# Prologue rework: filter solve kept as negated coefficients in one table, output constants folded in earlier, first weighted sign plane moved to the Scalar engine

A Trainium2 kernel in raw Bass, reviewed for correctness before it was run.

## The reference

~~~python
import numpy as np
import jax
import jax.numpy as jnp
def _softmax(x, axis=-1):
    return jax.nn.softmax(x, axis=axis)
def _gelu(x):
    return jax.nn.gelu(x, approximate=True)
def _silu(x):
    return jax.nn.silu(x)
def _sigmoid(x):
    return jax.nn.sigmoid(x)
def _layernorm(x, axis=-1, eps=1e-05):
    m = jnp.mean(x, axis=axis, keepdims=True)
    v = jnp.var(x, axis=axis, keepdims=True)
    return (x - m) / jnp.sqrt(v + eps)
def _scatter_add(tgt, idx, src, axis=0):
    return tgt.at[idx].add(src)
def _segment_sum(src, seg, n):
    return jax.ops.segment_sum(src, seg, n)
kernel_name = 'mk_conv_preact_d1_conv_nhwc128_r4_3df941'
def setup_inputs(seed: int=0):
    np.random.seed(seed)
    _w = jnp.asarray
    def _rec_inputs():
        import jax
        import jax.numpy as jnp
        _gk = jax.random.key(seed)
        x = -0.0003957 + 1 * jax.random.normal(jax.random.fold_in(_gk, 1), (32, 56, 56, 32), jnp.float32)
        return x
    x = _rec_inputs()
    def _L0_conv_setup():
        import jax, jax.numpy as jnp
        import numpy as np
        M_FILTERS = 5
        key = jax.random.key(seed)
        ks = jax.random.split(key, 5)
        X = jax.random.normal(ks[0], (32, 56, 56, 32), dtype=jnp.float32)
        W = jax.random.normal(ks[1], (3, 3, 32, 32), dtype=jnp.float32) * 0.1
        beta = jax.random.normal(ks[2], (3,), dtype=jnp.float32)
        v = jax.random.normal(ks[3], (3,), dtype=jnp.float32) * 0.1
        bias = jax.random.normal(ks[4], (3,), dtype=jnp.float32) * 0.1
        return {'X': X, 'W': W, 'beta': beta, 'v': v, 'bias': bias, 'stride': 1}
    _L0_conv_all = _L0_conv_setup()
    _L0_conv_in = {k: v for k, v in _L0_conv_all.items() if k in ('W', 'beta', 'v', 'bias')}
    del _L0_conv_all
    return {'x': x, 'L0_conv_W': _L0_conv_in['W'], 'L0_conv_beta': _L0_conv_in['beta'], 'L0_conv_v': _L0_conv_in['v'], 'L0_conv_bias': _L0_conv_in['bias']}
def reference(x, L0_conv_W, L0_conv_beta, L0_conv_v, L0_conv_bias):
    import jax
    import jax.numpy as jnp
    def _L0_conv_ref(X, W, beta, v, bias, stride):
        import jax, jax.numpy as jnp
        import numpy as np
        M_FILTERS = 5
        M = M_FILTERS
        N = beta.shape[0]
        mean = jnp.mean(W)
        std = jnp.sqrt(jnp.var(W))
        us = jnp.asarray([-1.0 + i * 2.0 / (M - 1) for i in range(M)], dtype=W.dtype)
        B = jnp.sign(W[None] - mean + us[:, None, None, None, None] * std)
        Bf = B.reshape(M, -1).T
        wf = W.reshape(-1)
        alpha = jnp.linalg.solve(Bf.T @ Bf, Bf.T @ wf)
        W_eff = jnp.einsum('m,mhwio->hwio', alpha, B)
        sum_alpha = jnp.sum(alpha)
        def conv(A):
            return jax.lax.conv_general_dilated(A, W_eff, window_strides=(stride, stride), padding='SAME', dimension_numbers=('NHWC', 'HWIO', 'NHWC'))
        out = jnp.zeros(conv(jnp.zeros_like(X)).shape, dtype=X.dtype)
        for n in range(N):
            An = jnp.sign(jnp.clip(X + v[n], 0.0, 1.0) - 0.5)
            out = out + beta[n] * (conv(An) + sum_alpha * bias[n])
        return out
    def _gn(v, G=32, eps=1e-05):
        B_, H_, W_, C_ = v.shape
        g = v.reshape(B_, H_, W_, G, C_ // G)
        m = jnp.mean(g, axis=(1, 2, 4), keepdims=True)
        s = jnp.var(g, axis=(1, 2, 4), keepdims=True)
        return ((g - m) / jnp.sqrt(s + eps)).reshape(v.shape)
    def _ln_c(v, eps=1e-06):
        m = jnp.mean(v, axis=-1, keepdims=True)
        s = jnp.var(v, axis=-1, keepdims=True)
        return (v - m) / jnp.sqrt(s + eps)
    def _ln_t(v, eps=1e-05):
        m = jnp.mean(v, axis=-1, keepdims=True)
        s = jnp.var(v, axis=-1, keepdims=True)
        return (v - m) / jnp.sqrt(s + eps)
    def _to_tokens(v):
        B_, H_, W_, C_ = v.shape
        return v.reshape(B_, H_ * W_, C_)
    def _from_tokens(t, like):
        return t.reshape(like.shape)
    x = x + _L0_conv_ref(_gn(x), L0_conv_W, L0_conv_beta, L0_conv_v, L0_conv_bias, 1)
    return x
_drawn_inputs = setup_inputs
def setup_inputs(seed=0):
    import zlib
    import numpy as np
    out = dict(_drawn_inputs(seed))
    spreads = {}
    factors = {'L0_conv_bias': 34.0}
    for name, (base, spread) in spreads.items():
        noise = np.random.default_rng([zlib.crc32(name.encode()), seed]).standard_normal(out[name].shape)
        drawn = base * np.exp(spread * noise) if base else spread * noise
        out[name] = jnp.asarray(drawn.astype(out[name].dtype))
    for name, factor in factors.items():
        out[name] = (out[name] * factor).astype(out[name].dtype)
    return out
~~~

## The kernel before

This version passed the check below.

~~~python
from contextlib import ExitStack
import concourse.bass as bass
from concourse import mybir
FP32 = mybir.dt.float32
FP16 = mybir.dt.float16
ALU = mybir.AluOpType
ACT = mybir.ActivationFunctionType
AX = mybir.AxisListType
IMAGES, H, W, C = 32, 56, 56, 32
TAPS = 3
N_ACT = 3
M_FIL = 5
PAIRS = IMAGES // 2
ROWS = 2 * H
G = 4
BLOCKS = W // G
POS = BLOCKS * ROWS
HP = H + 2
BLK = 2 * HP
CHUNKS = 4
CB = [4, 4, 4, 2]
CO = [4, 4, 4, 3]
BANK = 512
UNROLL = 4
AHEAD = 3
GRID = 2.0 ** 9
LO_SCALE = 2.0 ** 10
W_SCALE = 2.0 ** 10
ROUND = 1.5 * 2.0 ** 23
GN_EPS = 1e-5
GC = C // 2
GP = GC * (M_FIL + 1)
def preact_conv_kernel(nc, x, w, beta, v, bias, out):
    ctx = ExitStack()
    with ctx:
        def sb(name, shape, dt=FP32):
            return ctx.enter_context(nc.sbuf_tensor(name, shape, dt))
        def ps(name, shape):
            return ctx.enter_context(nc.psum_tensor(name, shape, FP32))
        def sem(name):
            return ctx.enter_context(nc.semaphore(name))
        x_nat = [sb(f"x_nat{i}", [ROWS, W * C]) for i in range(UNROLL)]
        y_nat = [sb(f"y_nat{i}", [ROWS, W * C]) for i in range(2)]
        x_ch = [sb(f"x_ch{i}", [128, 2, BLOCKS, H]) for i in range(2)]
        signs = [sb(f"signs{i}", [128, N_ACT, BLOCKS, 2, H], FP16) for i in range(2)]
        part1 = sb("part1", [128, POS], FP16)
        part2 = sb("part2", [128, POS], FP16)
        part3 = sb("part3", [128, POS], FP16)
        part4 = sb("part4", [128, POS], FP16)
        half_hi = sb("half_hi", [128, POS], FP16)
        s_even = [sb(f"s_even{i}", [128, 2, BLOCKS * BLK], FP16) for i in range(2)]
        s_odd = [sb(f"s_odd{i}", [128, 2, (BLOCKS + 1) * BLK], FP16) for i in range(2)]
        y_ch = [sb(f"y_ch{i}", [128, 4 * ROWS]) for i in range(2)]
        raw_stats = [sb(f"raw_stats{i}", [128, 2, 2, 6]) for i in range(2)]
        lane_stats = [sb(f"lane_stats{i}", [128, 2, 3]) for i in range(2)]
        spread_stats = [sb(f"spread_stats{i}", [128, G, 6]) for i in range(2)]
        moments = [sb(f"moments{i}", [128, 2, 2]) for i in range(2)]
        var_eps = sb("var_eps", [128, 2])
        root = sb("root", [128, 2])
        inv_root = sb("inv_root", [128, 2])
        twice_dev = sb("twice_dev", [128, 2])
        neg_thr = [sb(f"neg_thr{i}", [128, N_ACT, 2]) for i in range(2)]
        ident = sb("ident", [128, 128])
        own_group = sb("own_group", [128, G])
        same_ch = sb("same_ch", [128, G, C])
        same_ch_row = sb("same_ch_row", [128, C])
        wait_carrier = sb("wait_carrier", [128, 2, 2])
        dve_carrier = sb("dve_carrier", [128, 1])
        opening = sb("opening", [128, 8])
        ones = sb("ones", [128, 128])
        eps_col = sb("eps_col", [128, 1])
        params = sb("params", [128, 3, N_ACT])
        beta_bias = sb("beta_bias", [128, N_ACT])
        magn = sb("magn", [128, N_ACT])
        pick = sb("pick", [128, 2, N_ACT])
        order = sb("order", [128, 2, N_ACT])
        tmp = sb("tmp", [128, 9, N_ACT])
        ratio_hi = sb("ratio_hi", [128, 2])
        ratio_lo = sb("ratio_lo", [128, 2])
        w_raw = sb("w_raw", [128, TAPS, 2, C])
        filt = sb("filt", [128, TAPS, 2, C, M_FIL + 1])
        gram_prod = sb("gram_prod", [GP, M_FIL + 1, GC])
        w_stat = sb("w_stat", [128, 16])
        w_bias = sb("w_bias", [128, M_FIL])
        gram_lane = sb("gram_lane", [GP, M_FIL + 1])
        gram_spread = sb("gram_spread", [GP, M_FIL, M_FIL + 1])
        own_filter = sb("own_filter", [GP, M_FIL])
        same_col = sb("same_col", [GP, GC])
        gram = sb("gram", [128, M_FIL, M_FIL + 1])
        outer = sb("outer", [128, M_FIL, M_FIL + 1])
        neg_row = sb("neg_row", [128, M_FIL, M_FIL + 1])
        alpha = sb("alpha", [128, M_FIL])
        inv = sb("inv", [128, M_FIL])
        size = sb("size", [128, 3])
        w_eff = sb("w_eff", [128, TAPS, 2, C])
        w_mm = sb("w_mm", [128, 3, TAPS, 2, C], FP16)
        y_scale = sb("y_scale", [128, 1])
        y_const = sb("y_const", [128, 1])
        x_ps = [ps(f"x_ps{i}", [128, BANK]) for i in range(2)]
        conv_ps = [ps(f"conv_ps{i}", [128, BANK]) for i in range(2)]
        y_ps = [ps(f"y_ps{i}", [128, BANK]) for i in range(2)]
        stat_ps = ps("stat_ps", [128, BANK])
        w_ps = ps("w_ps", [128, BANK])
        x_loaded = [[sem(f"x_{half}_loaded{i}") for i in range(UNROLL)] for half in ("left", "right")]
        x_transposed = sem("x_transposed")
        x_copied = [sem(f"x_copied{i}") for i in range(2)]
        lanes_ready = sem("lanes_ready")
        gathered = sem("gathered")
        moments_ready = sem("moments_ready")
        root_ready = sem("root_ready")
        thr_ready = sem("thr_ready")
        signed = sem("signed")
        hi_made, lo_made = sem("hi_made"), sem("lo_made")
        shifted_hi = [sem(f"shifted_hi{i}") for i in range(2)]
        shifted_lo = [sem(f"shifted_lo{i}") for i in range(2)]
        conv_done = sem("conv_done")
        y_scaled = [sem(f"y_scaled{i}") for i in range(2)]
        y_transposed = sem("y_transposed")
        y_added = [sem(f"y_added{i}") for i in range(2)]
        y_stored = [sem(f"y_stored{i}") for i in range(2)]
        last_stored = sem("last_stored")
        ident_zero, ident_ready = sem("ident_zero"), sem("ident_ready")
        same_ch_ready = sem("same_ch_ready")
        pads_ready = sem("pads_ready")
        order_ready = sem("order_ready")
        ratios_ready = sem("ratios_ready")
        divisor_ready, inverse_ready = sem("divisor_ready"), sem("inverse_ready")
        pool_vec = sem("pool_vec")
        params_loaded = sem("params_loaded")
        bias_loaded = sem("bias_loaded")
        w_loaded = sem("w_loaded")
        consts_ready = sem("consts_ready")
        w_lane_stats = sem("w_lane_stats")
        w_summed = sem("w_summed")
        w_var_ready = sem("w_var_ready")
        w_root_ready = sem("w_root_ready")
        w_bias_ready = sem("w_bias_ready")
        w_signed = sem("w_signed")
        w_copied = sem("w_copied")
        corners_zero = sem("corners_zero")
        gram_made = sem("gram_made")
        gram_lanes = sem("gram_lanes")
        gram_summed = sem("gram_summed")
        w_ready = sem("w_ready")
        out_terms_ready = sem("out_terms_ready")
        vec = sem("vec")
        lo_parts = sem("lo_parts")
        x_pairs = x.rearrange("(n a) h w c -> n (a h) (w c)", a=2)
        out_pairs = out.rearrange("(n a) h w c -> n (a h) (w c)", a=2)
        OPEN = 1
        def place(j, k, depth):
            return k % depth, (UNROLL // depth) * j + k // depth
        def stages(k0):
            return dict(load=k0 + UNROLL < PAIRS and k0 >= 0, bring=k0 + AHEAD < PAIRS,
                        stats=0 <= k0 + 2 < PAIRS, weigh=0 <= k0 + 1 < PAIRS, conv=k0 >= 0)
        WARM = 10
        HALF = C * 31
        HALVES = [slice(0, HALF), slice(HALF, W * C)]
        LAST = C * 47
        LOOP = 3
        FULL = dict(load=True, bring=True, stats=True, weigh=True, conv=True)
        def main_steps(eng, step):
            with eng.Fori(0, LOOP) as j:
                for k in range(UNROLL):
                    step(j, k, **FULL)
            for k in range(UNROLL):
                step(LOOP, k, **stages(UNROLL * LOOP + k))
        def load_filter(eng, o):
            eng.dma_start(w_raw[C * o:C * (o + TAPS), :, o, :], w.rearrange("a k i o -> (k i) a o"))\
                .then_inc(w_loaded, 16)
        block = ctx.enter_context(nc.Block())
        @block.sync
        def _(sp):
            def load_x(j, k, half):
                s, _ = place(j, k, UNROLL)
                sp.dma_start(x_nat[s][:, HALVES[half]], x_pairs[4 * j + k][:, HALVES[half]])\
                    .then_inc(x_loaded[half][s], 16)
            load_filter(sp, 0)
            load_x(0, 0, 0)
            load_x(0, 0, 1)
            sp.dma_start(params[:, 1, :], v.partition_broadcast(128)).then_inc(params_loaded, 16)
            for k in range(1, UNROLL):
                load_x(0, k, 0)
                load_x(0, k, 1)
            sp.dma_start(params[:, 2, :], bias.partition_broadcast(128)).then_inc(bias_loaded, 16)
            def step(j, k, load, bring, stats, weigh, conv):
                if weigh:
                    b, uses = place(j, k + 1, 2)
                    for part, made, shifted in ((0, hi_made, shifted_hi), (1, lo_made, shifted_lo)):
                        sp.wait_ge(made, 4 * j + k + 2)
                        sp.dma_start(s_odd[b][0:64, part, BLK:], s_even[b][64:128, part, :])\
                            .then_inc(shifted[b], 16)
                        sp.dma_start(s_odd[b][64:128, part, 0:BLOCKS * BLK], s_even[b][0:64, part, :])\
                            .then_inc(shifted[b], 16)
                if conv:
                    last_pair = isinstance(j, int) and 4 * j + k == PAIRS - 1
                    b, uses = place(j, k, 2)
                    for half, cols in enumerate(HALVES):
                        if last_pair and half == 1:
                            sp.wait_ge(y_added[0], OPEN + 2 * (4 * j + k) + half + 1)
                            sp.dma_start(out_pairs[4 * j + k][:, HALF:LAST], y_nat[b][:, HALF:LAST])\
                                .then_inc(last_stored, 16)
                            cols = slice(LAST, W * C)
                        sp.wait_ge(y_added[1], OPEN + 2 * (4 * j + k) + half + 1)
                        if load:
                            load_x(j, k + UNROLL, half)
                        sp.dma_start(out_pairs[4 * j + k][:, cols], y_nat[b][:, cols]).then_inc(y_stored[b], 16)
            step(0, -1, **stages(-1))
            main_steps(sp, step)
            for b in range(2):
                sp.wait_ge(y_stored[b], 16 * (OPEN + PAIRS))
            sp.wait_ge(last_stored, 16)
        @block.gpsimd
        def _(pool):
            pool.memset(ident[:], 0.0).then_inc(ident_zero, 1)
            pool.wait_ge(ident_zero, 1)
            pool.affine_select(out=ident[:], in_=ident[:], compare_op=ALU.not_equal, fill=1.0, base=0,
                               pattern=[[-1, 128]], channel_multiplier=1).then_inc(ident_ready, 1)
            tt, ts = nc.gpsimd.tensor_tensor, nc.gpsimd.tensor_scalar
            done = {"n": 0}
            def mark(ins):
                ins.then_inc(pool_vec, 1)
                done["n"] += 1
            def link(ins):
                mark(ins)
                pool.wait_ge(pool_vec, done["n"])
            def order_beta():
                pool.wait_ge(params_loaded, 32)
                mark(nc.gpsimd.tensor_copy(tmp[:, 1, :], params[:, 0, :]))
                mark(ts(tmp[:, 2, :], params[:, 1, :], 0.5, 0.5, ALU.subtract, ALU.mult))
                for n in range(N_ACT):
                    link(ts(magn[:, n:n + 1], params[:, 0, n:n + 1], -1.0, params[:, 0, n:n + 1], ALU.mult, ALU.max))
                mark(ts(tmp[:, 0, 1:2], magn[:, 1:2], magn[:, 2:3], 1.0, ALU.is_ge, ALU.mult))
                mark(ts(tmp[:, 0, 0:1], magn[:, 0:1], magn[:, 1:2], 1.0, ALU.is_ge, ALU.mult))
                link(ts(tmp[:, 0, 2:3], magn[:, 0:1], magn[:, 2:3], 1.0, ALU.is_ge, ALU.mult))
                link(tt(pick[:, 0, 0:1], tmp[:, 0, 0:1], tmp[:, 0, 2:3], ALU.mult))
                link(ts(pick[:, 1, 0:1], pick[:, 0, 0:1], -1.0, 1.0, ALU.mult, ALU.add))
                link(tt(pick[:, 0, 1:2], tmp[:, 0, 1:2], pick[:, 1, 0:1], ALU.mult))
                link(tt(pick[:, 0, 2:3], pick[:, 1, 0:1], pick[:, 0, 1:2], ALU.subtract))
                link(ts(pick[:, 1, 1:3], pick[:, 0, 1:3], -1.0, 1.0, ALU.mult, ALU.add))
                src = tmp[:, 1:3, :]
                mark(tt(tmp[:, 3:5, :], src, pick[:, 0:1, :].broadcast_to([128, 2, N_ACT]), ALU.mult))
                mark(tt(tmp[:, 5:7, 0:2], src[:, :, 1:3], pick[:, 1:2, 1:3].broadcast_to([128, 2, 2]), ALU.mult))
                link(tt(tmp[:, 7:9, 0:2], src[:, :, 0:1].broadcast_to([128, 2, 2]),
                        pick[:, 0:1, 1:3].broadcast_to([128, 2, 2]), ALU.mult))
                tt(order[:, :, 1:3], tmp[:, 5:7, 0:2], tmp[:, 7:9, 0:2], ALU.add).then_inc(order_ready, 1)
                tt(order[:, :, 0:1], tmp[:, 3:5, 0:1], tmp[:, 3:5, 1:2], ALU.add).then_inc(order_ready, 1)
                pool.wait_ge(order_ready, 2)
                tt(order[:, :, 0:1], order[:, :, 0:1], tmp[:, 3:5, 2:3], ALU.add).then_inc(order_ready, 1)
                pool.wait_ge(order_ready, 3)
            def split_ratios():
                link(ts(tmp[:, 5, 0:1], order[:, 0, 0:1], 0.0, 1.0, ALU.is_equal, ALU.mult))
                tt(tmp[:, 5, 1:2], tmp[:, 5, 0:1], order[:, 0, 0:1], ALU.add).then_inc(divisor_ready, 1)
                pool.wait_ge(inverse_ready, 1)
                link(ts(tmp[:, 6, 0:2], order[:, 0, 1:3], tmp[:, 5, 2:3], 1.0, ALU.mult, ALU.mult))
                link(ts(tmp[:, 7, 0:2], tmp[:, 6, 0:2], GRID, ROUND, ALU.mult, ALU.add))
                ts(ratio_hi[:], tmp[:, 7, 0:2], ROUND, 1.0 / GRID, ALU.subtract, ALU.mult).then_inc(ratios_ready, 1)
                pool.wait_ge(ratios_ready, 1)
                tt(ratio_lo[:], tmp[:, 6, 0:2], ratio_hi[:], ALU.subtract).then_inc(ratios_ready, 1)
                pool.wait_ge(ratios_ready, 2)
                ts(ratio_lo[:], ratio_lo[:], LO_SCALE, 1.0, ALU.mult, ALU.mult).then_inc(ratios_ready, 1)
            for i, (s, n) in enumerate([(conv_done, 1), (y_transposed, 1), (y_scaled[0], 1), (y_scaled[1], 1),
                                        (y_added[0], 1), (y_added[1], 1), (y_stored[0], 16), (y_stored[1], 16)]):
                pool.memset(opening[:, i:i + 1], 0.0).then_inc(s, n)
            for b in range(2):
                edge = s_even[b][:].rearrange("p s (r h) -> p (s r) h", h=HP)
                pool.memset(edge[:, :, 0], 0.0).then_inc(pads_ready, 1)
                pool.memset(edge[:, :, HP - 1], 0.0).then_inc(pads_ready, 1)
                pool.memset(s_odd[b][:, :, 0:BLK], 0.0).then_inc(pads_ready, 1)
                pool.memset(s_odd[b][:, :, BLOCKS * BLK:], 0.0).then_inc(pads_ready, 1)
            pool.wait_ge(w_loaded, 32)
            pool.tensor_copy(filt[0:96, :, 0, :, M_FIL], w_raw[0:96, :, 0, :]).then_inc(w_copied, 1)
            order_beta()
            split_ratios()
            pool.wait_ge(ratios_ready, 3)
            pool.wait_ge(w_copied, 1)
            pool.wait_ge(w_signed, M_FIL)
            pool.memset(filt[0:C, :, 1, :, 0:M_FIL], 0.0).then_inc(corners_zero, 1)
            pool.memset(filt[3 * C:4 * C, :, 0, :, 0:M_FIL], 0.0).then_inc(corners_zero, 1)
            pool.wait_ge(corners_zero, 2)
            def step(j, k, load, bring, stats, weigh, conv):
                if not weigh:
                    return
                r = 4 * j + k + 1
                b, _ = place(j, k + 1, 2)
                if conv:
                    pool.wait_ge(lo_made, r)
                    pool.wait_ge(conv_done, OPEN + CHUNKS * (r - 1))
                else:
                    pool.wait_ge(pads_ready, 8)
                for n, part in ((1, part3), (2, part4)):
                    pool.wait_ge(signed, 6 * r + 2 * n)
                    pool.tensor_tensor(wait_carrier[:, n - 1, :], ratio_lo[:], ratio_lo[:], ALU.add)
                    pool.tensor_scalar(part[:], signs[b][:, n].rearrange("p i a h -> p (i a h)"),
                                       ratio_lo[:, n - 1:n], 1.0, ALU.mult, ALU.mult).then_inc(lo_parts, 1)
                pool.wait_ge(lo_parts, 2 * (r + 1))
                pool.tensor_tensor(s_even[b][:, 1, :].rearrange("p (r h) -> p r h", h=HP)[:, :, 1:1 + H],
                                   part3[:].rearrange("p (r h) -> p r h", h=H),
                                   part4[:].rearrange("p (r h) -> p r h", h=H), ALU.add).then_inc(lo_made, 1)
            step(0, -1, **stages(-1))
            main_steps(pool, step)
        @block.scalar
        def _(act):
            load_filter(act, 1)
            act.dma_start(params[:, 0, :], beta.partition_broadcast(128)).then_inc(params_loaded, 16)
            def copy_in(j, k, c):
                q = k + AHEAD
                b, _ = place(j, q, 2)
                if c == 0 and not (isinstance(j, int) and 4 * j + q < 2):
                    act.wait_ge(signed, 6 * (4 * j + q - 1))
                act.wait_ge(x_transposed, CHUNKS * (4 * j + q) + c + 1)
                n = CB[c]
                act.activation(x_ch[b][:, :, 4 * c:4 * c + n, :].rearrange("p a i h -> p i a h"),
                               x_ps[c % 2][:, 0:n * ROWS].rearrange("p (i a h) -> p i a h", a=2, h=H),
                               ACT.Copy).then_inc(x_copied[c % 2], 1)
            def sign(j, k, n, a):
                b, _ = place(j, k, 2)
                act.activation(signs[b][:, n, :, a, :], x_ch[b][:, a], ACT.Sign,
                               bias=neg_thr[b][:, n, a:a + 1]).then_inc(signed, 1)
            def take_root(j, k):
                b, _ = place(j, k + 2, 2)
                act.wait_ge(moments_ready, 2 * (4 * j + k + 3))
                act.activation(root[:], moments[b][:, :, 1], ACT.Sqrt, bias=eps_col[:]).then_inc(root_ready, 1)
            def scale_out(j, k, c):
                b = c % 2
                act.wait_ge(conv_done, OPEN + CHUNKS * (4 * j + k) + c + 1)
                act.wait_ge(y_transposed, OPEN + CHUNKS * (4 * j + k) + c - 1 if c else
                            OPEN + CHUNKS * (4 * j + k))
                n = CB[c] * ROWS
                if CO[c] > CB[c]:
                    act.activation(y_ch[b][0:C, n:n + ROWS], conv_ps[b][0:C, n:n + ROWS], ACT.Copy,
                                   scale=y_scale[0:C, :])
                act.activation(y_ch[b][:, 0:n], conv_ps[b][:, 0:n], ACT.Copy,
                               scale=y_scale[:]).then_inc(y_scaled[b], 1)
            def step(j, k, load, bring, stats, weigh, conv):
                if weigh:
                    sign(j, k + 1, 2, 1)
                    sign(j, k + 1, 0, 0)
                if conv:
                    scale_out(j, k, 0)
                if weigh:
                    sign(j, k + 1, 0, 1)
                if conv:
                    scale_out(j, k, 1)
                if stats:
                    take_root(j, k)
                if bring:
                    copy_in(j, k, 0)
                if stats:
                    act.wait_ge(thr_ready, 3 * (4 * j + k + 3))
                    if not (isinstance(j, int) and 4 * j + k < 0):
                        act.wait_ge(hi_made, 4 * j + k + 1)
                        act.wait_ge(lo_made, 4 * j + k + 1)
                    sign(j, k + 2, 1, 0)
                if conv:
                    scale_out(j, k, 2)
                if bring:
                    copy_in(j, k, 1)
                if conv:
                    scale_out(j, k, 3)
                if bring:
                    copy_in(j, k, 2)
                    copy_in(j, k, 3)
                if stats:
                    sign(j, k + 2, 1, 1)
                    sign(j, k + 2, 2, 0)
            act.wait_ge(w_var_ready, 1)
            act.activation(w_stat[:, 5:6], w_stat[:, 4:5], ACT.Sqrt).then_inc(w_root_ready, 1)
            for c in range(CHUNKS):
                copy_in(0, -3, c)
            act.wait_ge(w_bias_ready, M_FIL)
            for m in range(M_FIL):
                act.activation(filt[:, :, :, :, m], w_raw[:], ACT.Sign, bias=w_bias[:, m:m + 1]).then_inc(w_signed, 1)
                if m >= M_FIL - 3 and m < M_FIL - 1:
                    copy_in(0, -2, m - (M_FIL - 3))
            act.wait_ge(consts_ready, 1)
            take_root(0, -2)
            act.wait_ge(thr_ready, 3)
            sign(0, 0, 1, 0)
            copy_in(0, -2, 2)
            sign(0, 0, 1, 1)
            copy_in(0, -2, 3)
            sign(0, 0, 2, 0)
            sign(0, 0, 2, 1)
            take_root(0, -1)
            sign(0, 0, 0, 0)
            sign(0, 0, 0, 1)
            for c in range(CHUNKS):
                copy_in(0, -1, c)
            act.wait_ge(thr_ready, 6)
            for n, a in ((1, 0), (1, 1), (2, 0)):
                sign(0, 1, n, a)
            act.wait_ge(out_terms_ready, 1)
            main_steps(act, step)
        @block.vector
        def _(dve):
            done = {"n": 0, "base": 0}
            def mark(ins):
                ins.then_inc(vec, 1)
                done["n"] += 1
            def count():
                return done["n"]
            def settle(n=None):
                dve.wait_ge(vec, done["base"] + (done["n"] if n is None else n))
            def link(ins):
                mark(ins)
                settle()
            tt, ts, stt = nc.vector.tensor_tensor, nc.vector.tensor_scalar, nc.vector.scalar_tensor_tensor
            nc.vector.memset(w_raw[0:C, :, 1, :], 0.0)
            nc.vector.memset(w_raw[3 * C:4 * C, :, 0, :], 0.0)
            for i in range(2):
                mark(nc.vector.memset(lane_stats[i][:], 1.0))
            nc.vector.memset(ones[:], 1.0)
            nc.vector.memset(eps_col[:], GN_EPS).then_inc(consts_ready, 1)
            def masks():
                dve.wait_ge(ident_ready, 1)
                mark(nc.vector.reduce_sum(own_group[:], ident[:].rearrange("p (g c) -> p g c", g=G), axis=AX.X))
                mark(nc.vector.reduce_sum(same_ch_row[:], ident[:].rearrange("p (g c) -> p c g", g=G), axis=AX.X))
                n = count()
                col = ident[0:GP, 0:GP].rearrange("p (c m) -> p m c", c=GC)
                mark(nc.vector.reduce_sum(own_filter[:], col[:, 0:M_FIL], axis=AX.X))
                mark(nc.vector.reduce_sum(same_col[:], col.rearrange("p m c -> p c m"), axis=AX.X))
                settle(n)
                nc.vector.tensor_copy(same_ch[:], same_ch_row[:].unsqueeze(1).broadcast_to([128, G, C]))\
                    .then_inc(same_ch_ready, 1)
            def filter_lanes():
                dve.wait_ge(w_loaded, 32)
                link(nc.vector.bn_stats(w_stat[0:96, 6:12], w_raw[0:96, :, 0, :]))
                link(nc.vector.bn_aggr(w_stat[0:96, 0:2], w_stat[0:96, 6:12]))
                link(tt(w_stat[0:96, 2:3], w_stat[0:96, 0:1], w_stat[0:96, 0:1], ALU.mult))
                tt(w_stat[0:96, 1:2], w_stat[0:96, 1:2], w_stat[0:96, 2:3], ALU.add).then_inc(w_lane_stats, 1)
            def filter_var():
                dve.wait_ge(w_summed, 1)
                link(ts(w_stat[:, 12:14], w_ps[:, 0:2], 1.0 / 96, None, ALU.mult))
                link(tt(w_stat[:, 3:4], w_stat[:, 12:13], w_stat[:, 12:13], ALU.mult))
                tt(w_stat[:, 4:5], w_stat[:, 13:14], w_stat[:, 3:4], ALU.subtract).then_inc(w_var_ready, 1)
            def filter_bias():
                dve.wait_ge(w_root_ready, 1)
                dve.wait_ge(w_var_ready, 1)
                link(nc.vector.reciprocal(w_stat[:, 14:15], w_stat[:, 5:6]))
                link(tt(w_stat[:, 14:15], w_stat[:, 14:15], w_stat[:, 4:5], ALU.mult))
                link(tt(w_stat[:, 15:16], w_stat[:, 14:15], w_stat[:, 5:6], ALU.add))
                for m in range(M_FIL):
                    u = -1.0 + m * 2.0 / (M_FIL - 1)
                    stt(w_bias[:, m:m + 1], w_stat[:, 15:16], 0.5 * u, w_stat[:, 12:13],
                        ALU.mult, ALU.subtract).then_inc(w_bias_ready, 1)
            def filter_gram():
                dve.wait_ge(gram_made, 1)
                link(tt(gram_prod[:], w_ps[0:GP, 0:GP].rearrange("p (c m) -> p m c", c=GC),
                        same_col[:].unsqueeze(1).broadcast_to([GP, M_FIL + 1, GC]), ALU.mult))
                link(nc.vector.reduce_sum(gram_lane[:], gram_prod[:], axis=AX.X))
                tt(gram_spread[:], own_filter[:].unsqueeze(2).broadcast_to([GP, M_FIL, M_FIL + 1]),
                   gram_lane[:].unsqueeze(1).broadcast_to([GP, M_FIL, M_FIL + 1]), ALU.mult).then_inc(gram_lanes, 1)
            def eliminate(m):
                g = gram[:]
                r = M_FIL - 1 - m
                mark(nc.vector.reciprocal(inv[:, m:m + 1], g[:, m, m:m + 1]))
                if r:
                    link(tt(outer[:, m + 1:, m + 1:], g[:, m, m + 1:M_FIL].unsqueeze(2).broadcast_to([128, r, r + 1]),
                            g[:, m, m + 1:].unsqueeze(1).broadcast_to([128, r, r + 1]), ALU.mult))
                    mark(stt(gram[:, m + 1:, m + 1:], outer[:, m + 1:, m + 1:], inv[:, m:m + 1],
                             g[:, m + 1:, m + 1:], ALU.mult, ALU.subtract))
                    n = count()
                    mark(ts(neg_row[:, m, m + 1:], g[:, m, m + 1:], inv[:, m:m + 1], -1.0, ALU.mult, ALU.mult))
                else:
                    n = count()
                    settle()
                mark(ts(alpha[:, m:m + 1], g[:, m, M_FIL:], inv[:, m:m + 1], None, ALU.mult))
                settle(n)
            def substitute():
                settle()
                for m in range(M_FIL - 1, 0, -1):
                    link(stt(alpha[:, 0:m], neg_row[:, 0:m, m], alpha[:, m:m + 1], alpha[:, 0:m], ALU.mult, ALU.add))
            def filter_parts():
                flat_w = w_eff[:].rearrange("p a o c -> p (a o c)")
                fl = [filt[:, :, :, :, m].rearrange("p a o c -> p (a o c)") for m in range(M_FIL)]
                dve.wait_ge(corners_zero, 2)
                mark(stt(w_stat[:, 6:11], alpha[:], -1.0, alpha[:], ALU.mult, ALU.max))
                link(ts(flat_w, fl[0], alpha[:, 0:1], None, ALU.mult))
                mark(nc.vector.reduce_sum(size[:, 0:1], w_stat[:, 6:11], axis=AX.X))
                link(stt(flat_w, fl[1], alpha[:, 1:2], flat_w, ALU.mult, ALU.add))
                mark(nc.vector.reciprocal(size[:, 1:2], size[:, 0:1]))
                link(stt(flat_w, fl[2], alpha[:, 2:3], flat_w, ALU.mult, ALU.add))
                mark(ts(size[:, 2:3], size[:, 1:2], W_SCALE, None, ALU.mult))
                link(stt(flat_w, fl[3], alpha[:, 3:4], flat_w, ALU.mult, ALU.add))
                mark(ts(y_scale[:], size[:, 0:1], order[:, 0, 0:1], 1.0 / W_SCALE, ALU.mult, ALU.mult))
                link(stt(flat_w, fl[4], alpha[:, 4:5], flat_w, ALU.mult, ALU.add))
                wm = [w_mm[:, i].rearrange("p a o c -> p (a o c)") for i in range(3)]
                ts(wm[0], flat_w, size[:, 2:3], None, ALU.mult).then_inc(w_ready, 1)
                dve.wait_ge(w_ready, 1)
                stt(wm[1], flat_w, size[:, 2:3], wm[0], ALU.mult, ALU.subtract).then_inc(w_ready, 1)
                ts(wm[2], wm[0], 1.0 / LO_SCALE, None, ALU.mult).then_inc(w_ready, 1)
            def out_const():
                mark(nc.vector.reduce_sum(w_stat[:, 0:1], alpha[:], axis=AX.X))
                dve.wait_ge(bias_loaded, 16)
                link(tt(beta_bias[:], params[:, 0, :], params[:, 2, :], ALU.mult))
                link(nc.vector.reduce_sum(w_stat[:, 1:2], beta_bias[:], axis=AX.X))
                tt(y_const[:], w_stat[:, 0:1], w_stat[:, 1:2], ALU.mult).then_inc(out_terms_ready, 1)
                dve.wait_ge(out_terms_ready, 1)
            def flat(b, n):
                return signs[b][:, n].rearrange("p i a h -> p (i a h)")
            def rows(t):
                return t.rearrange("p (r h) -> p r h", h=H)
            def add_x(j, k, c):
                b, _ = place(j, k, 2)
                s, _ = place(j, k, UNROLL)
                dve.wait_ge(y_transposed, OPEN + CHUNKS * (4 * j + k) + c + 1)
                lo, hi = max(16 * c - 1, 0), min(16 * c + 15, W)
                off = C if c == 0 else 0
                stt(y_nat[b][:, C * lo:C * hi], y_ps[c % 2][0:ROWS, off:off + C * (hi - lo)],
                    y_const[0:ROWS, :], x_nat[s][:, C * lo:C * hi],
                    ALU.add, ALU.add).then_inc(y_added[c % 2], 1)
            def lane_moments(j, k, half):
                b, _ = place(j, k, 2)
                for i in range(2):
                    dve.wait_ge(x_copied[i], 2 * (4 * j + k) + half + 1)
                for a in range(2):
                    mark(nc.vector.bn_stats(raw_stats[b][:, a, half, :],
                                            x_ch[b][:, a, 7 * half:7 * half + 7, :].rearrange("p i h -> p (i h)")))
            def spread_lanes(j, k):
                b, _ = place(j, k, 2)
                for a in range(2):
                    mark(nc.vector.bn_aggr(lane_stats[b][:, a, 1:3],
                                           raw_stats[b][:, a].rearrange("p i s -> p (i s)")))
                settle()
                tt(spread_stats[b][:], own_group[:].unsqueeze(2).broadcast_to([128, G, 6]),
                   lane_stats[b][:].rearrange("p a s -> p (a s)").unsqueeze(1).broadcast_to([128, G, 6]),
                   ALU.mult).then_inc(lanes_ready, 1)
            def pair_moments(j, k):
                q = 4 * j + k
                b, _ = place(j, k, 2)
                st = stat_ps[:, 0:G * 6].rearrange("p (g a s) -> p g a s", g=G, a=2)
                for a in range(2):
                    nc.vector.bn_aggr(moments[b][:, a, :], st[:, :, a, :]).then_inc(moments_ready, 1)
                dve.wait_ge(moments_ready, 2 * (q + 1))
                mark(ts(var_eps[:], moments[b][:, :, 1], GN_EPS, None, ALU.add))
            def thresholds(j, k):
                q = 4 * j + k
                b, _ = place(j, k, 2)
                dve.wait_ge(root_ready, q + 1)
                link(nc.vector.reciprocal(inv_root[:], root[:]))
                link(tt(twice_dev[:], var_eps[:], inv_root[:], ALU.mult))
                link(tt(twice_dev[:], twice_dev[:], root[:], ALU.add))
                for n in range(N_ACT):
                    stt(neg_thr[b][:, n, :], twice_dev[:], order[:, 1, n:n + 1], moments[b][:, :, 0],
                        ALU.mult, ALU.subtract).then_inc(thr_ready, 1)
            def weigh_sign(j, k, n, part):
                b, _ = place(j, k, 2)
                dve.wait_ge(signed, 6 * (4 * j + k) + 2 * n)
                mark(ts(part[:], flat(b, n), ratio_hi[:, n - 1:n], None, ALU.mult))
            def sum_high(j, k, before=True):
                r = 4 * j + k
                b, _ = place(j, k, 2)
                dve.wait_ge(signed, 6 * (r + 1))
                if before:
                    dve.wait_ge(conv_done, OPEN + CHUNKS * (r - 1))
                else:
                    dve.wait_ge(pads_ready, 8)
                tt(s_even[b][:, 0, :].rearrange("p (r h) -> p r h", h=HP)[:, :, 1:1 + H], rows(half_hi[:]),
                   signs[b][:, 0].rearrange("p i a h -> p (i a) h"), ALU.add).then_inc(hi_made, 1)
            def step(j, k, load, bring, stats, weigh, conv):
                if stats:
                    lane_moments(j, k + 2, 1)
                    settle()
                    tt(dve_carrier[:], eps_col[:], eps_col[:], ALU.add)
                    spread_lanes(j, k + 2)
                if weigh:
                    weigh_sign(j, k + 1, 1, part1)
                if weigh:
                    dve.wait_ge(signed, 6 * (4 * j + k + 1) + 4)
                if stats:
                    dve.wait_ge(gathered, 4 * j + k + 3)
                if weigh:
                    weigh_sign(j, k + 1, 2, part2)
                if stats:
                    pair_moments(j, k + 2)
                if weigh:
                    settle()
                    link(tt(half_hi[:], part1[:], part2[:], ALU.add))
                    sum_high(j, k + 1)
                if stats:
                    thresholds(j, k + 2)
                dve.wait_ge(y_stored[k % 2], 16 * (OPEN + 4 * j + 2 * (k // 2)))
                add_x(j, k, 0)
                add_x(j, k, 1)
                if bring:
                    lane_moments(j, k + AHEAD, 0)
                add_x(j, k, 2)
                add_x(j, k, 3)
            filter_lanes()
            masks()
            filter_var()
            filter_bias()
            lane_moments(0, 0, 0)
            lane_moments(0, 0, 1)
            settle()
            spread_lanes(0, 0)
            lane_moments(0, 1, 0)
            dve.wait_ge(divisor_ready, 1)
            nc.vector.reciprocal(tmp[:, 5, 2:3], tmp[:, 5, 1:2]).then_inc(inverse_ready, 1)
            dve.wait_ge(gathered, 1)
            pair_moments(0, 0)
            dve.wait_ge(order_ready, 3)
            thresholds(0, 0)
            filter_gram()
            dve.wait_ge(gram_summed, 1)
            link(nc.vector.tensor_copy(gram[:], w_ps[:, 128:128 + 30].rearrange("p (m n) -> p m n", m=M_FIL)))
            eliminate(0)
            eliminate(1)
            lane_moments(0, 1, 1)
            settle()
            spread_lanes(0, 1)
            eliminate(2)
            dve.wait_ge(gathered, 2)
            pair_moments(0, 1)
            eliminate(3)
            thresholds(0, 1)
            dve.wait_ge(ratios_ready, 3)
            weigh_sign(0, 0, 1, part1)
            eliminate(4)
            weigh_sign(0, 0, 2, part2)
            settle()
            link(tt(half_hi[:], part1[:], part2[:], ALU.add))
            sum_high(0, 0, before=False)
            substitute()
            filter_parts()
            out_const()
            lane_moments(0, 2, 0)
            start = done["n"]
            with dve.Fori(0, LOOP) as j:
                done["base"] = UNROLL * MARKS_PER_STEP * j
                for k in range(UNROLL):
                    step(j, k, **FULL)
                assert done["n"] - start == UNROLL * MARKS_PER_STEP, (done["n"] - start) / UNROLL
            done["base"], done["n"] = 0, start + UNROLL * MARKS_PER_STEP * LOOP
            for k in range(UNROLL):
                step(LOOP, k, **stages(UNROLL * LOOP + k))
        @block.tensor
        def _(pe):
            def bring_in(j, k, c):
                q = k + AHEAD
                s, uses = place(j, q, UNROLL)
                if c < 2:
                    pe.wait_ge(x_loaded[c][s], 16 * (uses + 1))
                if not (isinstance(j, int) and 4 * j + q == 0 and c < 2):
                    pe.wait_ge(x_copied[c % 2], 2 * (4 * j + q) + c // 2)
                for i in range(CB[c]):
                    blk = 4 * c + i
                    last = nc.tensor.transpose(x_ps[c % 2][:, i * ROWS:(i + 1) * ROWS],
                                               x_nat[s][:, 128 * blk:128 * (blk + 1)], ident[0:ROWS, 0:ROWS])
                last.then_inc(x_transposed, 1)
            def gather_lanes(j, k):
                q = 4 * j + k + 2
                b, _ = place(j, k + 2, 2)
                pe.wait_ge(lanes_ready, q + 1)
                if not (isinstance(j, int) and q == 0):
                    pe.wait_ge(moments_ready, 2 * q)
                nc.tensor.matmul(stat_ps[:, 0:6 * G], same_ch[:].rearrange("p g c -> p (g c)"),
                                 spread_stats[b][:].rearrange("p g s -> p (g s)"),
                                 start=True, stop=True).then_inc(gathered, 1)
            PRODUCTS = [(0, 0), (0, 1), (1, 2)]
            def convolve(j, k, c, stats=False, first_pair=False):
                b, uses = place(j, k, 2)
                bank = c % 2
                pe.wait_ge(y_scaled[bank], OPEN + 2 * (4 * j + k) + c // 2)
                even = s_even[b][:].rearrange("p s (r h) -> p s r h", h=HP)
                odd = s_odd[b][:].rearrange("p s (r h) -> p s r h", h=HP)
                for n, (part, kind) in enumerate(PRODUCTS):
                    if n == 1 and stats:
                        gather_lanes(j, k)
                    if first_pair and c == 0:
                        pe.wait_ge(w_ready, n + 1)
                    if c == 0 and n in (0, 2):
                        made, shifted = ((hi_made, shifted_hi), (lo_made, shifted_lo))[part]
                        pe.wait_ge(made, 4 * j + k + 1)
                        pe.wait_ge(shifted[b], 32 * (uses + 1))
                    for t in range(TAPS):
                        first, end = n == 0 and t == 0, n == 2 and t == TAPS - 1
                        wt = w_mm[:, kind, t].rearrange("p o c -> p (o c)")
                        r0 = 2 * 4 * c
                        nc.tensor.matmul(conv_ps[bank][0:64, 0:CO[c] * ROWS], wt,
                                         odd[:, part, r0:r0 + 2 * CO[c], t:t + H], start=first, stop=end)
                        last = nc.tensor.matmul(conv_ps[bank][64:128, 0:CB[c] * ROWS], wt,
                                                even[:, part, r0:r0 + 2 * CB[c], t:t + H], start=first, stop=end)
                last.then_inc(conv_done, 1)
            def bring_out(j, k, c):
                bank = c % 2
                pe.wait_ge(y_scaled[bank], OPEN + 2 * (4 * j + k) + c // 2 + 1)
                pe.wait_ge(y_added[bank], OPEN + 2 * (4 * j + k) + c // 2)
                for i in range(CO[c]):
                    p = 128 if i < CB[c] else C
                    last = nc.tensor.transpose(y_ps[bank][0:ROWS, 128 * i:128 * i + p],
                                               y_ch[bank][0:p, i * ROWS:(i + 1) * ROWS], ident[0:p, 0:p])
                last.then_inc(y_transposed, 1)
            def step(j, k, load, bring, stats, weigh, conv, first_pair=False):
                if conv:
                    convolve(j, k, 0, first_pair=first_pair)
                    convolve(j, k, 1, stats)
                if bring:
                    bring_in(j, k, 0)
                if conv:
                    bring_out(j, k, 0)
                    convolve(j, k, 2)
                if bring:
                    bring_in(j, k, 1)
                if conv:
                    bring_out(j, k, 1)
                    convolve(j, k, 3)
                if bring:
                    bring_in(j, k, 2)
                if conv:
                    bring_out(j, k, 2)
                if bring:
                    bring_in(j, k, 3)
                if conv:
                    bring_out(j, k, 3)
            pe.wait_ge(w_lane_stats, 1)
            pe.wait_ge(consts_ready, 1)
            nc.tensor.matmul(w_ps[:, 0:2], ones[0:96, :], w_stat[0:96, 0:2], start=True, stop=True)\
                .then_inc(w_summed, 1)
            pe.wait_ge(ident_ready, 1)
            for c in range(CHUNKS):
                bring_in(0, -3, c)
            bring_in(0, -2, 0)
            bring_in(0, -2, 1)
            pe.wait_ge(same_ch_ready, 1)
            gather_lanes(0, -2)
            pe.wait_ge(w_signed, M_FIL)
            pe.wait_ge(w_copied, 1)
            for a in range(TAPS):
                for h in range(C // GC):
                    col = slice(GC * h, GC * (h + 1))
                    fc = filt[0:96, a, 0, col, :].rearrange("p c m -> p (c m)")
                    last = nc.tensor.matmul(w_ps[0:GP, 0:GP], fc, fc, start=a + h == 0,
                                            stop=(a + 1) * (h + 1) == TAPS * (C // GC))
            last.then_inc(gram_made, 1)
            bring_in(0, -2, 2)
            bring_in(0, -2, 3)
            pe.wait_ge(gram_lanes, 1)
            nc.tensor.matmul(w_ps[:, 128:128 + 30], ones[0:GP, :], gram_spread[:].rearrange("p m n -> p (m n)"),
                             start=True, stop=True).then_inc(gram_summed, 1)
            bring_in(0, -1, 0)
            bring_in(0, -1, 1)
            gather_lanes(0, -1)
            bring_in(0, -1, 2)
            bring_in(0, -1, 3)
            for _ in range(WARM):
                nc.tensor.matmul(y_ps[1][:, 0:128], ones[:], ones[:], start=True, stop=True)
            step(0, 0, **FULL, first_pair=True)
            with pe.Fori(0, LOOP) as j:
                for k in range(1, UNROLL + 1):
                    step(j, k, **FULL)
            for k in range(1, UNROLL):
                step(LOOP, k, **stages(UNROLL * LOOP + k))
MARKS_PER_STEP = 13
_INS = ["x", "L0_conv_W", "L0_conv_beta", "L0_conv_v", "L0_conv_bias"]
def kernel(**inputs):
    import numpy as np
    import concourse.bacc as bacc
    from concourse.bass_utils import run_bass_kernel_spmd
    nc = bacc.Bacc("TRN2", target_bir_lowering=False, num_devices=1)
    arrays, args = {}, []
    for name in _INS:
        a = np.ascontiguousarray(inputs[name])
        arrays[f"in_{name}"] = a
        args.append(nc.dram_tensor(f"in_{name}", a.shape, mybir.dt.from_np(a.dtype), kind="ExternalInput").ap())
    out = nc.dram_tensor("out_0", inputs["x"].shape, FP32, kind="ExternalOutput").ap()
    preact_conv_kernel(nc, *args, out)
    r = run_bass_kernel_spmd(nc, [arrays], core_ids=[0])
    return r.results[0]["out_0"]
~~~

## The change

The change shortens the serial Vector-engine work before the main loop. The least-squares solve drops its separate `alpha` tile: each `neg_row` row holds its right-hand-side column, so the negated coefficients come from the same instruction. The minus sign is then cancelled in the weight scale and the output constant. The beta·bias sum and one lane-statistics instruction move into a stretch spent waiting on the filter Gram matrix, the first `part1` plane is made by the Scalar engine, and that engine is released as soon as `y_scale` exists.

~~~diff
--- before.py
+++ after.py
@@ -88,9 +88,8 @@
         same_col = sb("same_col", [GP, GC])
         gram = sb("gram", [128, M_FIL, M_FIL + 1])
         outer = sb("outer", [128, M_FIL, M_FIL + 1])
         neg_row = sb("neg_row", [128, M_FIL, M_FIL + 1])
-        alpha = sb("alpha", [128, M_FIL])
         inv = sb("inv", [128, M_FIL])
         size = sb("size", [128, 3])
         w_eff = sb("w_eff", [128, TAPS, 2, C])
         w_mm = sb("w_mm", [128, 3, TAPS, 2, C], FP16)
@@ -141,9 +140,10 @@
         gram_made = sem("gram_made")
         gram_lanes = sem("gram_lanes")
         gram_summed = sem("gram_summed")
         w_ready = sem("w_ready")
-        out_terms_ready = sem("out_terms_ready")
+        y_scale_ready = sem("y_scale_ready")
+        part1_made = sem("part1_made")
         vec = sem("vec")
         lo_parts = sem("lo_parts")
         x_pairs = x.rearrange("(n a) h w c -> n (a h) (w c)", a=2)
         out_pairs = out.rearrange("(n a) h w c -> n (a h) (w c)", a=2)
@@ -381,17 +381,21 @@
             sign(0, 0, 1, 1)
             copy_in(0, -2, 3)
             sign(0, 0, 2, 0)
             sign(0, 0, 2, 1)
+            act.wait_ge(signed, 2)
+            act.wait_ge(ratios_ready, 3)
+            act.activation(part1[:], signs[0][:, 1].rearrange("p i a h -> p (i a h)"), ACT.Copy,
+                           scale=ratio_hi[:, 0:1]).then_inc(part1_made, 1)
             take_root(0, -1)
             sign(0, 0, 0, 0)
             sign(0, 0, 0, 1)
             for c in range(CHUNKS):
                 copy_in(0, -1, c)
             act.wait_ge(thr_ready, 6)
             for n, a in ((1, 0), (1, 1), (2, 0)):
                 sign(0, 1, n, a)
-            act.wait_ge(out_terms_ready, 1)
+            act.wait_ge(y_scale_ready, 1)
             main_steps(act, step)
         @block.vector
         def _(dve):
             done = {"n": 0, "base": 0}
@@ -451,53 +455,54 @@
                 link(nc.vector.reduce_sum(gram_lane[:], gram_prod[:], axis=AX.X))
                 tt(gram_spread[:], own_filter[:].unsqueeze(2).broadcast_to([GP, M_FIL, M_FIL + 1]),
                    gram_lane[:].unsqueeze(1).broadcast_to([GP, M_FIL, M_FIL + 1]), ALU.mult).then_inc(gram_lanes, 1)
             def eliminate(m):
-                g = gram[:]
                 r = M_FIL - 1 - m
-                mark(nc.vector.reciprocal(inv[:, m:m + 1], g[:, m, m:m + 1]))
+                mark(nc.vector.reciprocal(inv[:, m:m + 1], gram[:, m, m:m + 1]))
                 if r:
-                    link(tt(outer[:, m + 1:, m + 1:], g[:, m, m + 1:M_FIL].unsqueeze(2).broadcast_to([128, r, r + 1]),
-                            g[:, m, m + 1:].unsqueeze(1).broadcast_to([128, r, r + 1]), ALU.mult))
+                    mark(tt(outer[:, m + 1:, m + 1:],
+                            gram[:, m, m + 1:M_FIL].unsqueeze(2).broadcast_to([128, r, r + 1]),
+                            gram[:, m, m + 1:].unsqueeze(1).broadcast_to([128, r, r + 1]), ALU.mult))
+                settle()
+                if r:
                     mark(stt(gram[:, m + 1:, m + 1:], outer[:, m + 1:, m + 1:], inv[:, m:m + 1],
-                             g[:, m + 1:, m + 1:], ALU.mult, ALU.subtract))
-                    n = count()
-                    mark(ts(neg_row[:, m, m + 1:], g[:, m, m + 1:], inv[:, m:m + 1], -1.0, ALU.mult, ALU.mult))
-                else:
-                    n = count()
-                    settle()
-                mark(ts(alpha[:, m:m + 1], g[:, m, M_FIL:], inv[:, m:m + 1], None, ALU.mult))
+                             gram[:, m + 1:, m + 1:], ALU.mult, ALU.subtract))
+                n = count()
+                mark(ts(neg_row[:, m, m + 1:], gram[:, m, m + 1:], inv[:, m:m + 1], -1.0, ALU.mult, ALU.mult))
                 settle(n)
+            neg_alpha = neg_row[:, :, M_FIL]
             def substitute():
                 settle()
                 for m in range(M_FIL - 1, 0, -1):
-                    link(stt(alpha[:, 0:m], neg_row[:, 0:m, m], alpha[:, m:m + 1], alpha[:, 0:m], ALU.mult, ALU.add))
+                    link(stt(neg_alpha[:, 0:m], neg_row[:, 0:m, m], neg_alpha[:, m:m + 1], neg_alpha[:, 0:m],
+                             ALU.mult, ALU.add))
             def filter_parts():
-                flat_w = w_eff[:].rearrange("p a o c -> p (a o c)")
+                neg_w = w_eff[:].rearrange("p a o c -> p (a o c)")
                 fl = [filt[:, :, :, :, m].rearrange("p a o c -> p (a o c)") for m in range(M_FIL)]
                 dve.wait_ge(corners_zero, 2)
-                mark(stt(w_stat[:, 6:11], alpha[:], -1.0, alpha[:], ALU.mult, ALU.max))
-                link(ts(flat_w, fl[0], alpha[:, 0:1], None, ALU.mult))
+                mark(stt(w_stat[:, 6:11], neg_alpha, -1.0, neg_alpha, ALU.mult, ALU.max))
+                link(ts(neg_w, fl[0], neg_alpha[:, 0:1], None, ALU.mult))
                 mark(nc.vector.reduce_sum(size[:, 0:1], w_stat[:, 6:11], axis=AX.X))
-                link(stt(flat_w, fl[1], alpha[:, 1:2], flat_w, ALU.mult, ALU.add))
+                link(stt(neg_w, fl[1], neg_alpha[:, 1:2], neg_w, ALU.mult, ALU.add))
                 mark(nc.vector.reciprocal(size[:, 1:2], size[:, 0:1]))
-                link(stt(flat_w, fl[2], alpha[:, 2:3], flat_w, ALU.mult, ALU.add))
-                mark(ts(size[:, 2:3], size[:, 1:2], W_SCALE, None, ALU.mult))
-                link(stt(flat_w, fl[3], alpha[:, 3:4], flat_w, ALU.mult, ALU.add))
-                mark(ts(y_scale[:], size[:, 0:1], order[:, 0, 0:1], 1.0 / W_SCALE, ALU.mult, ALU.mult))
-                link(stt(flat_w, fl[4], alpha[:, 4:5], flat_w, ALU.mult, ALU.add))
+                ts(y_scale[:], size[:, 0:1], order[:, 0, 0:1], 1.0 / W_SCALE, ALU.mult, ALU.mult)\
+                    .then_inc(y_scale_ready, 1)
+                link(stt(neg_w, fl[2], neg_alpha[:, 2:3], neg_w, ALU.mult, ALU.add))
+                mark(ts(size[:, 2:3], size[:, 1:2], -W_SCALE, None, ALU.mult))
+                mark(nc.vector.reduce_sum(w_stat[:, 0:1], neg_alpha, axis=AX.X))
+                link(stt(neg_w, fl[3], neg_alpha[:, 3:4], neg_w, ALU.mult, ALU.add))
+                mark(stt(y_const[:], w_stat[:, 0:1], -1.0, w_stat[:, 1:2], ALU.mult, ALU.mult))
+                link(stt(neg_w, fl[4], neg_alpha[:, 4:5], neg_w, ALU.mult, ALU.add))
                 wm = [w_mm[:, i].rearrange("p a o c -> p (a o c)") for i in range(3)]
-                ts(wm[0], flat_w, size[:, 2:3], None, ALU.mult).then_inc(w_ready, 1)
+                ts(wm[0], neg_w, size[:, 2:3], None, ALU.mult).then_inc(w_ready, 1)
                 dve.wait_ge(w_ready, 1)
-                stt(wm[1], flat_w, size[:, 2:3], wm[0], ALU.mult, ALU.subtract).then_inc(w_ready, 1)
+                stt(wm[1], neg_w, size[:, 2:3], wm[0], ALU.mult, ALU.subtract).then_inc(w_ready, 1)
                 ts(wm[2], wm[0], 1.0 / LO_SCALE, None, ALU.mult).then_inc(w_ready, 1)
-            def out_const():
-                mark(nc.vector.reduce_sum(w_stat[:, 0:1], alpha[:], axis=AX.X))
+            def sum_beta_bias():
                 dve.wait_ge(bias_loaded, 16)
+                dve.wait_ge(params_loaded, 32)
                 link(tt(beta_bias[:], params[:, 0, :], params[:, 2, :], ALU.mult))
-                link(nc.vector.reduce_sum(w_stat[:, 1:2], beta_bias[:], axis=AX.X))
-                tt(y_const[:], w_stat[:, 0:1], w_stat[:, 1:2], ALU.mult).then_inc(out_terms_ready, 1)
-                dve.wait_ge(out_terms_ready, 1)
+                mark(nc.vector.reduce_sum(w_stat[:, 1:2], beta_bias[:], axis=AX.X))
             def flat(b, n):
                 return signs[b][:, n].rearrange("p i a h -> p (i a h)")
             def rows(t):
                 return t.rearrange("p (r h) -> p r h", h=H)
@@ -509,13 +514,13 @@
                 off = C if c == 0 else 0
                 stt(y_nat[b][:, C * lo:C * hi], y_ps[c % 2][0:ROWS, off:off + C * (hi - lo)],
                     y_const[0:ROWS, :], x_nat[s][:, C * lo:C * hi],
                     ALU.add, ALU.add).then_inc(y_added[c % 2], 1)
-            def lane_moments(j, k, half):
+            def lane_moments(j, k, half, images=(0, 1)):
                 b, _ = place(j, k, 2)
                 for i in range(2):
                     dve.wait_ge(x_copied[i], 2 * (4 * j + k) + half + 1)
-                for a in range(2):
+                for a in images:
                     mark(nc.vector.bn_stats(raw_stats[b][:, a, half, :],
                                             x_ch[b][:, a, 7 * half:7 * half + 7, :].rearrange("p i h -> p (i h)")))
             def spread_lanes(j, k):
                 b, _ = place(j, k, 2)
@@ -594,16 +599,18 @@
             lane_moments(0, 0, 0)
             lane_moments(0, 0, 1)
             settle()
             spread_lanes(0, 0)
-            lane_moments(0, 1, 0)
+            lane_moments(0, 1, 0, images=(0,))
             dve.wait_ge(divisor_ready, 1)
             nc.vector.reciprocal(tmp[:, 5, 2:3], tmp[:, 5, 1:2]).then_inc(inverse_ready, 1)
             dve.wait_ge(gathered, 1)
             pair_moments(0, 0)
             dve.wait_ge(order_ready, 3)
             thresholds(0, 0)
             filter_gram()
+            lane_moments(0, 1, 0, images=(1,))
+            sum_beta_bias()
             dve.wait_ge(gram_summed, 1)
             link(nc.vector.tensor_copy(gram[:], w_ps[:, 128:128 + 30].rearrange("p (m n) -> p m n", m=M_FIL)))
             eliminate(0)
             eliminate(1)
@@ -615,17 +622,15 @@
             pair_moments(0, 1)
             eliminate(3)
             thresholds(0, 1)
             dve.wait_ge(ratios_ready, 3)
-            weigh_sign(0, 0, 1, part1)
+            weigh_sign(0, 0, 2, part2)
             eliminate(4)
-            weigh_sign(0, 0, 2, part2)
-            settle()
+            dve.wait_ge(part1_made, 1)
             link(tt(half_hi[:], part1[:], part2[:], ALU.add))
             sum_high(0, 0, before=False)
             substitute()
             filter_parts()
-            out_const()
             lane_moments(0, 2, 0)
             start = done["n"]
             with dve.Fori(0, LOOP) as j:
                 done["base"] = UNROLL * MARKS_PER_STEP * j
~~~

## The check

The check is the build for the chip, then a run in the instruction-level simulator with its race detector on. The run must end, and the outputs must be finite and agree with the reference within bounds. The ways it can end:

A. it passes
B. a data race: two accesses to the same memory (SBUF, PSUM or DRAM) that nothing orders, a PSUM bank conflict among them
C. a semaphore race: a wait that different increments can meet, or an increment or clear that is not ordered with a wait and can change what the wait sees
D. deadlock or hang: instructions wait on each other for ever, whether the build finds the cycle, the simulator stops, or the run times out
E. NaN or inf turns up in an output or on the way
F. wrong values: finite, but they differ from the reference by more than the check allows
G. a read of memory that was never written or still holds another tile's data, or an access out of bounds
H. the build refuses the kernel: no space, an operand or instruction that the hardware rules do not allow, or a check of the builder such as low-precision accumulation
I. the chip stops the program with an error

## The review, before the run

**Sign algebra (numerics).**
- `stt(gram…, ALU.mult, ALU.subtract)` flips the sign of the remaining block at each step. `neg_row[:, m, m+1:]` is a ratio within row m, so that flip cancels.
- Column `M_FIL` of `neg_row` now holds −b_m. Back substitution `neg_alpha[0:m] += neg_row[0:m, m] * neg_alpha[m]` is linear, so it yields −alpha.
- `neg_w` is −W_eff and `size[:, 2:3]` carries `-W_SCALE`, so `wm[0]` and the residual `wm[1]` keep their old sign.
- `max(-a, a)` is unaffected by sign. `y_const` multiplies the sum of `neg_alpha` by −1.0.

**Uninitialised reads.** `neg_row` is written only right of its diagonal. Reads are `neg_row[:, 0:m, m]`, always above the diagonal, and column 5, which every row writes. Row 4 gets it from `neg_row[:, 4, 5:]` with r = 0. Nothing unwritten is read.

**`eliminate` ordering.**
- The full `settle()` follows both the reciprocal and `outer`, so `stt` and `ts` see finished `inv` and `outer`.
- `n = count()` is taken after the `gram` update, so `settle(n)` covers it before the next pivot.
- The `neg_row` instruction left in flight reads row m, which no later step writes. `substitute()` starts with a full settle.

**`filter_parts`, hazard by hazard.**
- `size[:, 0:1]` is settled by the `fl[1]` link before `reciprocal` and `y_scale` read it.
- `size[:, 1:2]` is settled by the `fl[2]` link.
- `size[:, 2:3]` and `w_stat[:, 0:1]` are settled by the `fl[3]` link.
- `y_const` is settled by the `fl[4]` link before any `add_x`, which replaces the removed wait.
- `order` was ordered earlier by `order_ready` ≥ 3.

**`w_stat` reuse.** `sum_beta_bias` overwrites column 1, which the first PE matmul read. `filter_var` already waited on `w_summed`. Its inputs are covered by `bias_loaded` 16 and `params_loaded` 32 (two DMAs of 16). Its reduction is marked, and many settles precede `y_const`.

**`part1` across engines (least trusted place).**
- ACT waits `signed` ≥ 2, which is exactly signs (1,0) and (1,1) of pair 0, and `ratios_ready` ≥ 3, Pool's last ratio increment.
- DVE waits `part1_made` before `half_hi`. That is a linked instruction, so the loop's `weigh_sign(..., part1)` is ordered after both the ACT write and the DVE read.
- ACT's later rewrite of `signs[0][:, 1]` waits `hi_made` ≥ 1, which lies downstream of `part1_made`.
- The removed DVE settle is covered: `weigh_sign(0, 0, 2, part2)` is marked before `eliminate(4)`, whose full `settle()` includes it.
- The scale column is `ratio_hi[:, 0:1]`, which matches n = 1. Values are on a 2^-9 grid with magnitude at most 1, so fp16 output is exact on either engine.

**Deadlock.**
- ACT's new wait on `ratios_ready` needs `inverse_ready`. DVE issues that before `pair_moments(0, 0)`, and ACT has already passed `thr_ready` 3, which comes later on DVE.
- The `x_copied` ≥ 3 and ≥ 4 waits for pair 1 are met by copies ACT issues before the new activation.
- `root_ready` 2 comes after that activation, but Pool's ratios do not need it.

**Split lane statistics.** Pair 1, half 0 is issued as images (0,) and then (1,). Both are settled before `spread_lanes(0, 1)`. `x_ch[1]` is not refilled until pair 3, after `thr_ready` 6 and `signed` 12.

**Early ACT release.** `y_scale_ready` covers `y_scale`, the only item `scale_out` took from the old wait. Weights reach PE through `w_ready`, and `y_const` is used by DVE alone.

**Counts and build.** Marks per step remain 2+2+1+1+1+1+3+2 = 13, since the loop uses the default `images`. No reference to `alpha`, `out_const` or `out_terms_ready` remains. The stride-6 `[128, 1]` scalar pointers have an ordinary shape; a builder refusal there is a small residual risk. PSUM use is unchanged.

Chances: A 91%, B 3%, C 1%, D 1%, E 0.5%, F 1.5%, G 0.5%, H 1%, I 0.5%.

Forecast: A

## The result

The version passed the check.

## An earlier try

An earlier version of this change failed with a data race:

~~~text
RaceCondition: Single-core race (core 0)
READ(signs0) without proper synchronization with prior op WRITE(signs0) which is Activation instruction #16, but this READ is only synchronized with Activation instructions through #15.
Prior Instruction I-517 : ACT Activation wait:S[thr_ready]>=3 out=[dt.float16@signs0_set+1568:[[4704, 128], [112, 14], [1, 56]]] in=[dt.float32@x_ch0_set:[[1568, 128], [1, 784]], dt.float32@neg_thr0_set+2:[[6, 128], [1, 1]], 1, 0] func=ActivationFunctionType.Sign  update:S[signed]++1
Current Instruction I-526 : ACT Activation wait:S[ratios_ready]>=3 out=[dt.float16@part1_set:[[1568, 128], [1, 1568]]] in=[dt.float16@signs0_set+1568:[[4704, 128], [1, 1568]], 0, dt.float32@ratio_hi_set:[[2, 128], [1, 1]], 0] func=ActivationFunctionType.Copy  update:S[part1_made]++1
~~~

From that version to this one:

~~~diff
--- before.py
+++ after.py
@@ -382,6 +382,7 @@
             copy_in(0, -2, 3)
             sign(0, 0, 2, 0)
             sign(0, 0, 2, 1)
+            act.wait_ge(signed, 2)
             act.wait_ge(ratios_ready, 3)
             act.activation(part1[:], signs[0][:, 1].rearrange("p i a h -> p (i a h)"), ACT.Copy,
                            scale=ratio_hi[:, 0:1]).then_inc(part1_made, 1)
~~~

## Why

**The deciding place: `part1` on the Scalar engine.** In the prologue ACT now reads a plane that ACT itself wrote. `sign(0, 0, 1, 0)` and `sign(0, 0, 1, 1)` fill `signs[0][:, 1]`, and the new `ACT.Copy` multiplies that plane by `ratio_hi[:, 0:1]`. Both sides sit in one queue, so a separate wait looks unnecessary.

The earlier try shows that it is needed. It differs from the passing version by one line, `act.wait_ge(signed, 2)`, and it was stopped with "this READ is only synchronized with Activation instructions through #15". The write named there has output offset 1568 (one plane of 14 × 112) in `signs0`, and it waits for `thr_ready` ≥ 3. That makes it `sign(0, 0, 1, 0)`.

If ACT's two DMA issues are counted, #15 falls on `take_root(0, -2)`. ACT learns of that instruction's completion through `root_ready`, DVE's `thresholds` and `thr_ready`. This numbering is an inference.

The value 2 is exact. Only `sign` increments `signed`, and its first two increments come from (1,0) and (1,1), which together make up the plane. A wait for 1 would leave (1,1) uncovered (not run).

**The rest of the hand-over.**
- `act.wait_ge(ratios_ready, 3)` orders Pool's write of `ratio_hi` before ACT's read.
- `dve.wait_ge(part1_made, 1)` orders ACT's write before DVE's `half_hi`. That sum is linked, so the loop's later writes of `part1` follow it.
- `part2` lost the plain `settle()` that used to stand before the sum. Its instruction is now marked ahead of `eliminate(4)`, whose inner `settle()` covers it. Issuing it after `eliminate(4)` without a new settle would leave it open (not run).

**No cycle.** In code order DVE issues the `inverse_ready` reciprocal, then `thresholds(0, 0)`, and later `thresholds(0, 1)`, which waits for `root_ready` 2. ACT gives that root after the new activation, which waits on Pool's ratios. From DVE, Pool's ratios need only `inverse_ready`, which DVE has already issued by then; Pool's other waits there are on loads and on its own work.

**Signs of the solve.** `ALU.subtract` in the `gram` update negates the remaining block, but each `neg_row` entry is a ratio within one row, so the negation cancels. Column 5 starts as −b. Adding `neg_row * neg_alpha` in `substitute` then gives −alpha. `-W_SCALE` restores the sign of `wm[0]` and `wm[1]`, and the −1.0 in `y_const` restores the constant. Leaving out either minus would give finite wrong values (not run).

**Settles in the solve.** `n = count()` stands after the `gram` update, so `settle(n)` covers it before the next pivot is read. The `neg_row` instruction still in flight reads row m, which no later step writes.

**Early release of ACT.** Of the values the old wait covered, `scale_out` takes only `y_scale`, and `y_scale_ready` is attached to its producer. `y_const` stays on DVE and is settled by the link on `fl[4]`. PE takes the weights through `w_ready`.

**Mark counts.** The prologue now has a different number of marks, but `start = done["n"]` absorbs that. The loop calls `lane_moments` with its default `images`, so 13 marks per step still holds, and the assert checks it at build.

**What is not settled.** No run drops `dve.wait_ge(params_loaded, 32)`. The earlier `order_ready` wait already lies downstream of the same loads, so the line may be redundant. No run shown gives a time either, so the gain the change aims at is unproved.

## On a chip

The simulator pass does not show the order of events on a chip or the time saved. The Trainium skill's page "VectorE: DVE Perf Modes" reports same-engine reads going stale when no semaphore stands between two consecutive instructions, including a ScalarE accumulator output used as the next `scale`. Whether the earlier version would have read stale signs on a chip, with other ACT instructions between the write and the read, is not shown.

## The review in hindsight

The forecast was right, and the place the review trusted least is the place where the earlier try failed. The step that decided it was "ACT waits `signed` ≥ 2, which is exactly signs (1,0) and (1,1) of pair 0", which matches the count of increments to the plane being read.

One thing is thin there. The review files this under "`part1` across engines" and never says that the wait guards a read of ACT's own output, nor that queue order would not have been enough. A reader could take the line for spare caution, while the earlier try shows the version fails without it.

A detail: the stride of 6 in a `[128, 1]` scalar pointer has a count of 1 and moves nothing. It matters in the multi-element views `neg_alpha[:, 0:m]` and `neg_row[:, 0:m, m]`.

## What to carry to other kernels

When an instruction moves to the engine that produced its input, the cross-engine wait disappears and a same-engine wait or an explicit drain must take its place, unless a wait already there lies downstream of the write. Queue order did not satisfy the race detector here, and a skill page reports stale same-engine reads on the chip. Count the producer's increments and wait for the one that completes the whole region being read. Check what a wait on some other input really lies downstream of: here the chain behind `ratios_ready` never waits for `signed`, so it did not cover the read.
